# Gated cross-attention with gathered position embeddings and routed LoRA feed-forward layer

A Trainium2 kernel in raw Bass, and a series of changes to it. Each change is traced through the code, then its result is given.

The kernel first computes position products for all row groups in a hop phase, stores them to `hop_dram`, and then runs 32 batch rounds. A batch round is split into a prepare part, an attention part and a feed-forward part, and one loop body runs these for three neighbouring rounds (`rp`, `ra`, `rf`), stepping `h` over `NH + 1` slots on every engine. Each engine has its own program; a `Stage` numbers an engine's steps on one semaphore, starts two rounds ahead, and `done` gives the value that another engine waits for. Transfers have their own semaphores that rise by 16 each, such as `xr_loaded`, `a_stored` and `out_stored`. Output tiles alternate between two buffers `out_tile[0]` and `out_tile[1]`: the vector engine writes one, the sync program stores it.

## The inputs

The reference program's inputs, by name, type and shape:

~~~text
x: float32 [32, 512, 512]
ctx_1024: float32 [32, 512, 512]
itok_SxS2_0_2016: int32 [512, 512]
L0_xattn_igate_w: float32 [8, 1536]
L0_xattn_igate_b: float32 [8]
L0_xattn_fgate_w: float32 [8, 1536]
L0_xattn_fgate_b: float32 [8]
L0_xattn_rpe: float32 [2017, 512]
L0_xattn_ln_w: float32 [512]
L0_xattn_ln_b: float32 [512]
L0_ffn_base_w: float32 [512, 512]
L0_ffn_base_b: float32 [512]
L0_ffn_gate_w: float32 [10, 512]
L0_ffn_lora_A: float32 [8, 16, 512]
L0_ffn_lora_B: float32 [8, 512, 16]
~~~

## The kernel

This version passes the check below. Parts that the changes do not touch are left out, as marked.

~~~python
from contextlib import ExitStack
import concourse.bass as bass
from concourse import mybir
P = 128
F32 = mybir.dt.float32
I32 = mybir.dt.int32
U32 = mybir.dt.uint32
ALU = mybir.AluOpType
ACT = mybir.ActivationFunctionType
AX_X = mybir.AxisListType.X
BANK = 512
LN_EPS = 1e-5
NORM_EPS = 1e-6
ROUTE_SCALING = 2.0
class Stage:
    BEFORE = 2
    def __init__(self, sem, steps):
        self.sem, self.steps = sem, list(steps)
        self.number = {s: n + 1 for n, s in enumerate(self.steps)}
        self.n = len(self.steps)
        self.at = 0
    def start(self, engine):
        engine.sem_inc(self.sem, self.BEFORE * self.n)
    def step(self, name):
        assert self.steps[self.at % self.n] == name, (name, self.steps[self.at % self.n])
        self.at += 1
        return 1
    def done(self, rnd, name, back=0):
        return rnd * self.n + ((self.BEFORE - back) * self.n + self.number[name])
class Round:
    def __init__(self, k, c):
        self.b, self.par, self.half = k * 2 + c, c % 2, k + c // 2
def build(nc, x, ctxt, hops, igate_w, igate_b, fgate_w, fgate_b, rpe, ln_w, ln_b,
          base_w, base_b, gate_w, lora_A, lora_B, out):
    B, S, DIM = x.shape
    NH = igate_w.shape[0]
    DH = DIM // NH
    KT = DIM // P
    ST = S // P
    E_ALL = gate_w.shape[0]
    E, RANK = lora_A.shape[0], lora_A.shape[1]
    ER = E * RANK
    HPT = P // DH
    assert HPT == 2 and ER == P and B * HPT * 2 == P and ST == 4 and KT == 4
    VG = P // B
    SEG_GROUPS = P // VG
    GROUPS = S // VG
    FG = 32
    GR = FG + NH
    Q_OFF = {3: 0, 0: 512, 2: 640, 1: 1024}
    K_OFF = {0: 0, 1: 512, 3: 896, 2: 1024}
    K_BANKS = [[0], [1, 3], [2]]
    CAUSAL = P * ST * (ST + 1) // 2
    with ExitStack() as ctx:
        def sem(name):
            return ctx.enter_context(nc.semaphore(name))
        psum = ctx.enter_context(nc.psum_tensor("psum", [P, 8 * BANK], F32))
        ARENA = 51900
        arena = ctx.enter_context(nc.sbuf_tensor("arena", [P, ARENA], F32))
        top = [0]
        def place(n):
            top[0] += n
            assert top[0] <= ARENA, top[0]
            return arena[:, top[0] - n:top[0]]
        def bank(n, width=BANK):
            return psum[:, n * BANK:n * BANK + width]
# ... lines 67 to 80 left out
        fg_b = place(1)
        after_constants = top[0]
        hopsT = place(ST * S).rearrange("p (t v) -> p t v", t=ST)
        x_group = [place(DIM) for _ in range(2)]
# ... lines 85 to 89 left out
        rowsT = [place(KT * S).rearrange("p (k m) -> p k m", k=KT) for _ in range(2)]
        after_hops_small = top[0]
        hop_out = [place(2 * VG * S) for _ in range(2)]
        top[0] = after_hops_small
        hops_raw = place(ST * S)
        base_raw = place(KT * DIM).rearrange("p (t d) -> p t d", t=KT)
# ... lines 96 to 99 left out
        mgate_sum = place(DIM)
        top[0] = after_constants
        xq = [place(DIM) for _ in range(2)]
        xq_norm = place(DIM)
# ... lines 104 to 108 left out
        a_all = place(NH * S).rearrange("p (h s) -> p h s", h=NH)
        hop_in = [place(CAUSAL) for _ in range(2)]
        scores = [place(CAUSAL) for _ in range(2)]
        decay = [place(CAUSAL) for _ in range(2)]
        scoresT = [place(CAUSAL) for _ in range(3)]
        attT = place(S)
        att = [place(ST * DIM).rearrange("p (t h d) -> p t h d", t=ST, h=NH) for _ in range(2)]
        x_res = [place(DIM) for _ in range(2)]
        att_c = place(DIM).rearrange("p (h d) -> p h d", h=NH)
        att_sq = place(DIM).rearrange("p (h d) -> p h d", h=NH)
        x1 = [place(DIM) for _ in range(2)]
        x1_b = [place(DIM) for _ in range(2)]
        ffn_x = place(DIM)
        ffn_xT = place(DIM).rearrange("p (k s) -> p k s", k=KT)
        mixT = place(P)
        mix = place(P)
        out_tile = [place(DIM) for _ in range(2)]
        g_z, g_m, g_l, g_c, g_a = [place(S) for _ in range(5)]
        g_rows = place(S)
        statT = [place(ST * GR).rearrange("p (t g) -> p t g", t=ST) for _ in range(2)]
        row_sum = place(ST * NH).rearrange("p (t h) -> p t h", t=ST)
        rden = place(ST * NH).rearrange("p (t h) -> p t h", t=ST)
        head_mu = place(NH)
        head_rs = place(NH)
        f_stats = place(16)
        logits = place(E_ALL)
        probs = place(E_ALL)
        route = place(64)
        print("arena", top[0])
        hop_dram = [nc.dram_tensor(f"hop_products_{s}", (NH * B, P, P * (s + 1)), F32).ap() for s in range(ST)]
        a_dram = nc.dram_tensor("gate_rows", (B, NH, S), F32).ap()
        weights_loaded = sem("weights_loaded")
        gate_rows_zero = sem("gate_rows_zero")
        mgates_loaded = sem("mgates_loaded")
        pool_setup = sem("pool_setup")
        dve_setup = sem("dve_setup")
        pe_setup = sem("pe_setup")
        passed = {e: sem(f"waits_passed_{e}") for e in ("dve", "pool")}
        setup_evac = sem("setup_evac")
        x_group_loaded = [sem(f"x_group_loaded{i}") for i in range(2)]
        hop_stored = [sem(f"hop_stored{i}") for i in range(2)]
        dve_q = Stage(sem("dve_q"), ["stats", "mean", "norm"])
        pe_q = Stage(sem("pe_q"), ["turn"])
        act_q = Stage(sem("act_q"), ["ln", "rstd", "lo", "hi"])
        gathered = [[sem(f"gathered{s}_{v}") for v in range(VG)] for s in range(ST)]
        def hop_order(nmt):
            tiles = [("turn", v, t) for v in range(VG) for t in range(nmt)]
            order = tiles[:2 * nmt]
            for v in range(VG):
                order.append(("prod", v))
                if v + 2 < VG:
                    order += tiles[(v + 2) * nmt:(v + 3) * nmt]
            return order
        def evacuated_by(nmt, step, part):
            return step[0] == "prod" or (step[1] * nmt + step[2]) % 2 == part
        pe_h, dve_h, act_h, pool_h = [], [], [], []
        for s in range(ST):
# ... lines 166 to 171 left out
        ctx_loaded = [sem(f"ctx_loaded{i}") for i in range(2)]
        a_stored = sem("a_stored")
        a_loaded = [sem(f"a_loaded{h}") for h in range(NH)]
        tiles = range(ST)
# ... lines 176 to 213 left out
        LAYER = [0, 1, 3, 5]
        NORM = [1, 2, 4, 6]
        ROUTE = [2, 3, 5, 7]
        BASE = [3, 4, 6, 8]
        xr_loaded = [sem(f"xr_loaded{i}") for i in range(2)]
        out_stored = [sem(f"out_stored{i}") for i in range(2)]
        dve_f_steps, act_f_steps, pe_f_steps, pool_f_steps = [], [], [], []
        for h in range(NH + 1):
# ... lines 222 to 243 left out
            for t in r_now:
                dve_f_steps += [(n, t) for n in ("max", "shift", "rsum", "prob", "top", "where", "which", "first",
                                                 "both", "pick", "guard", "rpick", "weight", "mix")]
                act_f_steps.append(("xT", t))
# ... lines 248 to 258 left out
        def stand_alone(engine, name):
            engine.sem_inc(passed[name], 1)
            passed_total[name] += repeats[0]
        def all_passed(engine, name):
            engine.wait_ge(passed[name], passed_total[name])
# ... lines 264 to 283 left out
        K_SCALE = float(DH) ** -0.5
        jobs.append(([mgate_sum[0:GR, k * P:(k + 1) * P] for k in range(KT)], GR, GR, gate_cT, 1.0 / K_SCALE, True))
        N_WEIGHTS = 16 * 10
        block = ctx.enter_context(nc.Block())
        def segment_over(engine, s):
            if s:
                for stages in (pe_h, dve_h, act_h, pool_h):
                    last = stages[s - 1]
                    engine.wait_ge(last.sem, last.done(SEG_GROUPS - 1, last.steps[-1]))
        def hops_over(engine):
            segment_over(engine, ST)
            for i in range(2):
                engine.wait_ge(hop_stored[i], 32 * (GROUPS // 2 + 1))
            engine.wait_ge(dve_q.sem, dve_q.done(GROUPS - 1, "norm"))
            engine.wait_ge(pe_q.sem, pe_q.done(GROUPS - 1, "turn"))
            engine.wait_ge(act_q.sem, act_q.done(GROUPS - 1, "hi"))
# ... lines 300 to 310 left out
        def rounds(run):
            def body(k, c, which):
                run(Round(k, c + 1) if "p" in which else None, Round(k, c) if "a" in which else None,
                    Round(k, c - 1) if "f" in which else None)
            return body
        def batch_loop(engine, run):
            body = rounds(run)
            body(0, -1, "p")
            body(0, 0, "pa")
            repeats[0] = B // 2 - 1
            with engine.Fori(0, repeats[0]) as k:
                body(k, 1, "paf")
                body(k, 2, "paf")
            repeats[0] = 1
            body(0, B - 1, "af")
            body(0, B, "f")
        def hop_copy(engine, copy, stages, s, g, k, par, o, part):
            nmt = s + 1
            stage = stages[s]
            engine.wait_ge(pe_h[s].sem, pe_h[s].done(g, o))
            v = o[1]
            if o[0] == "turn":
                n = v * nmt + o[2]
                engine.wait_ge(pe_h[s].sem, pe_h[s].done(g, ("prod", (v - 2) % VG), 1 if v < 2 else 0))
                copy(rowsT[v % 2][:, :, o[2] * P:(o[2] + 1) * P],
                     bank(1 + n % 2).rearrange("p (k m) -> p k m", k=KT)).then_inc(stage.sem, stage.step(o))
            else:
                if v == 0:
                    engine.wait_ge(hop_stored[par], k * 32 + (SEG_GROUPS // 2 * s + 1) * 32)
                i = 1 - part
                width = P * nmt
                lo = (i * VG + v) * width
                copy(hop_out[par][:, lo:lo + width], bank(3 + 2 * (v % 2) + i, width)).then_inc(
                    stage.sem, stage.step(o))
        @block.sync
        def _(sp):
            for i in range(2):
                sp.sem_inc(hop_stored[i], 32)
            sp.dma_start(hops_raw.bitcast(I32).rearrange("p (t m) -> p t m", t=ST),
                         hops.rearrange("(t p) m -> p t m", p=P)).then_inc(weights_loaded, 16)
            sp.dma_start(base_raw, base_o).then_inc(weights_loaded, 16)
            sp.dma_start(lora_a_raw, lora_A.rearrange("e r d -> (e r) d")).then_inc(weights_loaded, 16)
            sp.dma_start(gate_raw[0:E_ALL, :], gate_w[:, :]).then_inc(weights_loaded, 16)
            for t in range(KT):
                sp.dma_start(lora_b_raw[:, t, :, :],
                             lora_B.rearrange("e (t o) r -> t o e r", t=KT)[t]).then_inc(weights_loaded, 16)
            sp.dma_start(ln_w1, ln_w.partition_broadcast(P)).then_inc(weights_loaded, 16)
            sp.dma_start(ln_b_all, ln_b.partition_broadcast(P)).then_inc(weights_loaded, 16)
            sp.wait_ge(gate_rows_zero, 1)
            for dst, src in ((mgate_raw[0:NH, :], igate_w[:, :]), (mgate_raw[FG:GR, :], fgate_w[:, :]),
                             (ig_b[0:NH, :], igate_b.rearrange("(h o) -> h o", o=1)),
                             (fg_b[FG:GR, :], fgate_b.rearrange("(h o) -> h o", o=1)),
                             (base_b_all, base_b.partition_broadcast(P))):
                sp.dma_start(dst, src).then_inc(mgates_loaded, 16)
            def load_group(par, g):
                for v in range(VG):
                    sp.dma_start(x_group[par][v * B:(v + 1) * B, :], x_groups[g, v, :, :]).then_inc(
                        x_group_loaded[par], 16)
            load_group(0, 0)
            load_group(1, 1)
            sp.wait_ge(setup_evac, len(jobs))
            def hop_body(s, k, last):
                width = VG * P * (s + 1)
                for par in range(2):
                    g = k * 2 + par
                    if not last:
                        gg = g + SEG_GROUPS * s
                        sp.wait_ge(dve_q.sem, dve_q.done(gg, "norm"))
                        load_group(par, gg + 2)
                    sp.wait_ge(dve_h[s].sem, dve_h[s].done(g, ("prod", VG - 1)))
                    sp.wait_ge(act_h[s].sem, act_h[s].done(g, ("prod", VG - 1)))
                    for i in range(2):
                        sp.dma_start(hop_store[s][i, g, :, :],
                                     hop_out[par][:, i * width:(i + 1) * width]).then_inc(hop_stored[par], 16)
            hop_segments(sp, hop_body)
            hops_over(sp)
            def load_xq(r, t):
                sp.wait_ge(dve_p.sem, dve_p.done(r.b, ("norm", (t - 2) % ST), 1 if t < 2 else 0))
                sp.dma_start(xq[t % 2], x_tiles[r.b, t, :, :]).then_inc(xq_loaded[t % 2], 16)
            def load_hop(r, h):
                sp.wait_ge(dve_a.sem, dve_a.done(r.b, ("add", (h - 2) % NH), 1 if h < 2 else 0))
                for i in range(ST):
                    sp.dma_start(hop_in[h % 2][:, Q_OFF[i]:Q_OFF[i] + P * (i + 1)],
                                 hop_load[i][h, r.b, :, :]).then_inc(hop_loaded[h % 2], 16)
            def load_a(r, h):
                sp.wait_ge(act_a.sem, act_a.done(r.b, ("exp", h), 1))
                if h == 0:
                    sp.wait_ge(a_stored, r.b * 16 + 16)
                sp.dma_start(a_all[:, h, :], a_dram[r.b, h, :].partition_broadcast(P)).then_inc(a_loaded[h], 16)
            def run(rp, ra, rf):
                if rp:
                    sp.wait_ge(pe_a.sem, pe_a.done(rp.b, ("pv", 3), 2))
                    sp.dma_start(ctx_raw[rp.par], ctx_tiles[rp.b, :, :, :]).then_inc(ctx_loaded[rp.par], 16)
                for h in range(NH + 1):
                    if ra and h < NH - 1:
                        load_hop(ra, h + 1)
                    if rp and h == NH - 1:
                        load_hop(rp, 0)
                    if rp and h < ST:
                        load_xq(rp, h)
                    if rp and h == 6:
                        sp.wait_ge(dve_p.sem, dve_p.done(rp.b, "a"))
                        sp.dma_start(a_dram[rp.b, :, :], g_a[0:NH, :]).then_inc(a_stored, 16)
                    if rp and h == 7:
                        for i in range(NH - 1):
                            load_a(rp, i)
                    if rp and h == 8:
                        load_a(rp, NH - 1)
                    for t in tiles:
                        if rf and LAYER[t] == h:
                            sp.wait_ge(dve_f.sem, dve_f.done(rf.b, ("x1", (t - 2) % ST), 1 if t < 2 else 0))
                            sp.dma_start(x_res[t % 2], x_tiles[rf.b, t, :, :]).then_inc(xr_loaded[t % 2], 16)
                    for t in tiles:
                        if rf and BASE[t] == h:
                            sp.wait_ge(dve_f.sem, dve_f.done(rf.b, ("out", t)))
                            sp.dma_start(out_tiles[rf.b, t, :, :], out_tile[t % 2]).then_inc(out_stored[t % 2], 16)
            batch_loop(sp, run)
            for i in range(2):
                sp.wait_ge(out_stored[i], 16 * (2 * B))
        @block.gpsimd
        def _(pool):
            for s in range(ST):
                pool_h[s].start(pool)
            for st in (pool_p, pool_a, pool_f):
                st.start(pool)
            nc.gpsimd.memset(ident, 0.0).then_inc(pool_setup, 1)
            pool.wait_ge(pool_setup, 1)
            nc.gpsimd.affine_select(out=ident, in_=ident, compare_op=ALU.not_equal, fill=1.0, base=0,
                                    pattern=[[-1, P]], channel_multiplier=1).then_inc(pool_setup, 1)
            nc.gpsimd.memset(head_mask, 1.0).then_inc(pool_setup, 1)
            pool.wait_ge(pool_setup, 3)
            nc.gpsimd.affine_select(out=head_mask[:, 0:1], in_=head_mask[:, 0:1], compare_op=ALU.is_ge, fill=0.0,
                                    base=DH - 1, pattern=[[0, 1]], channel_multiplier=-1)
            nc.gpsimd.affine_select(out=head_mask[:, 1:2], in_=head_mask[:, 1:2], compare_op=ALU.is_ge, fill=0.0,
                                    base=-DH, pattern=[[0, 1]], channel_multiplier=1).then_inc(pool_setup, 1)
            nc.gpsimd.iota(experts.bitcast(I32), pattern=[[1, E_ALL]], base=0,
                           channel_multiplier=0).then_inc(pool_setup, 1)
            pool.wait_ge(pool_setup, 5)
            pool.wait_ge(setup_evac, len(jobs))
            def hop_body(s, k, last):
                nmt = s + 1
                for par in range(2):
                    g = k * 2 + par
                    here = index[par][:, 0:nmt * VG].rearrange("p (t v) -> p t v", t=nmt)
                    groups = hopsT.bitcast(I32).rearrange("p t (g v) -> p g t v", v=VG)
                    pool.wait_ge(pe_h[s].sem, pe_h[s].done(g, ("turn", VG - 1, nmt - 1), 2))
                    stand_alone(pool, "pool")
# ... lines 458 to 460 left out
                    for v in range(VG):
                        pool.wait_ge(pe_h[s].sem, pe_h[s].done(g, ("turn", v, nmt - 1), 1))
                        stand_alone(pool, "pool")
                        for t in range(nmt):
                            nc.gpsimd.indirect_dma_start(
                                out=rows[v][:, t, :], out_offset=None, in_=rpe[:, :],
                                in_offset=bass.IndirectOffsetOnAxis(ap=here[:, t, v:v + 1].bitcast(U32), axis=0),
                            ).then_inc(gathered[s][v], 16)
            hop_segments(pool, hop_body)
            hops_over(pool)
            def run(rp, ra, rf):
                for h in range(NH + 1):
# ... lines 473 to 504 left out
                    for k, at in enumerate((5, 6, 7, 8)):
                        if rp and h == at:
# ... lines 507 to 509 left out
                            for e in range(HPT):
                                last = nc.gpsimd.tensor_scalar(q_padT[:, k, e, :], qT[:, k, :], head_mask[:, e:e + 1],
                                                               None, ALU.mult)
                            last.then_inc(pool_p.sem, pool_p.step(("pad", k)))
            batch_loop(pool, run)
            all_passed(pool, "pool")
        @block.scalar
        def _(act):
            def rstd(stage, rnd, ln, power, dst, variance, scale=1.0):
                nc.scalar.activation(dst, variance, ACT.Ln, bias=eps_col, scale=scale).then_inc(
                    stage.sem, stage.step(ln))
                act.wait_ge(stage.sem, stage.done(rnd, ln))
                nc.scalar.activation(dst, dst, ACT.Exp, scale=-0.5).then_inc(stage.sem, stage.step(power))
# ... lines 523 to 529 left out
            def queries(par, g):
                stats(g)
                turned(par, g)
            def stats(g):
                act.wait_ge(dve_q.sem, dve_q.done(g, "mean"))
                rstd(act_q, g, "ln", "rstd", x_stats[:, 7:8], x_stats[:, 7:8])
            def turned(par, g):
                act.wait_ge(pe_q.sem, pe_q.done(g, "turn"))
                src = bank(0).rearrange("p (k b) -> p k b", b=B)
                dst = q_diag[par].rearrange("p (k e b) -> p k e b", e=2, b=B)
                for e, name in enumerate(("lo", "hi")):
                    rows_e = slice(e * DH, (e + 1) * DH)
                    nc.scalar.copy(dst[rows_e, :, e, :], src[rows_e]).then_inc(act_q.sem, act_q.step(name))
            act.wait_ge(dve_setup, 4)
            queries(0, 0)
            def hop_body(s, k, last):
                nmt = s + 1
                for par in range(2):
                    g = k * 2 + par
                    for o in hop_order(nmt):
                        ahead = g + (SEG_GROUPS * s + 1)
                        if o == ("prod", 1) and not (last and par):
                            stats(ahead)
                        if o == ("prod", VG - 2) and not (last and par):
                            act.wait_ge(pe_h[s].sem, pe_h[s].done(g, ("prod", VG - 1), 1))
                            turned(1 - par, ahead)
# ... lines 556 to 559 left out
            def run(rp, ra, rf):
# ... lines 561 to 573 left out
                def gates():
                    act.wait_ge(dve_p.sem, dve_p.done(rp.b, "abs"))
                    nc.scalar.activation(g_l[0:NH, :], g_l[0:NH, :], ACT.Exp, scale=-1.0).then_inc(
                        act_p.sem, act_p.step("exp"))
                    act.wait_ge(act_p.sem, act_p.done(rp.b, "exp"))
                    nc.scalar.activation(g_l[0:NH, :], g_l[0:NH, :], ACT.Ln, bias=1.0).then_inc(
                        act_p.sem, act_p.step("ln"))
                def floors():
                    act.wait_ge(dve_p.sem, dve_p.done(rp.b, "maxlog"))
                    nc.scalar.activation(g_rows[FG:GR, :], g_c[0:NH, :], ACT.Exp, scale=-1.0).then_inc(
                        act_p.sem, act_p.step("floor"))
                for h in range(NH + 1):
# ... lines 586 to 641 left out
                    if ra:
                        p = {3: 0, 5: 1, 7: 2, 8: 3}.get(h)
                        if p is not None:
                            act.wait_ge(pe_a.sem, pe_a.done(ra.b, ("pv", p)))
                            nc.scalar.copy(attT, bank(5)).then_inc(act_a.sem, act_a.step(("att", p)))
# ... lines 647 to 663 left out
        def _(dve):
# ... lines 665 to 679 left out
            nc.vector.tensor_tensor(mgate_sum[0:GR, :], mgate_raw[0:GR, DIM:2 * DIM], mgate_raw[0:GR, 2 * DIM:3 * DIM],
                                    ALU.add).then_inc(dve_setup, 1)
            nc.vector.tensor_scalar(ln_w1, ln_w1, 1.0, None, ALU.add).then_inc(dve_setup, 1)
            nc.vector.tensor_copy(experts, experts.bitcast(I32)).then_inc(dve_setup, 1)
            for n, (srcs, rows_in, cols, dst, scale, split) in enumerate(jobs):
                dve.wait_ge(pe_setup, n + 1)
                src = bank(n % 8, len(srcs) * cols)
                if split:
                    src = src.rearrange("p (k c) -> p k c", k=len(srcs))
                nc.vector.tensor_scalar(dst, src, scale, None, ALU.mult).then_inc(setup_evac, 1)
            dve.wait_ge(setup_evac, len(jobs))
            def query_stats(par, g, half):
                dve.wait_ge(x_group_loaded[par], half * 64 + 64)
                nc.vector.bn_stats(x_stats[:, 0:6], x_group[par]).then_inc(dve_q.sem, dve_q.step("stats"))
                dve.wait_ge(dve_q.sem, dve_q.done(g, "stats"))
                stand_alone(dve, "dve")
                nc.vector.bn_aggr(x_stats[:, 6:8], x_stats[:, 0:6]).then_inc(dve_q.sem, dve_q.step("mean"))
            def query_norm(par, g):
                dve.wait_ge(act_q.sem, act_q.done(g, "rstd"))
                dve.wait_ge(pe_q.sem, pe_q.done(g, "turn", 1))
                nc.vector.tensor_scalar(x_norm, x_group[par], x_stats[:, 6:7], x_stats[:, 7:8], ALU.subtract,
                                        ALU.mult).then_inc(dve_q.sem, dve_q.step("norm"))
            query_stats(0, 0, 0)
            query_norm(0, 0)
            def hop_body(s, k, last):
                nmt = s + 1
                for par in range(2):
                    g = k * 2 + par
                    ahead = g + (SEG_GROUPS * s + 1)
                    for o in hop_order(nmt):
                        if evacuated_by(nmt, o, 0):
                            hop_copy(dve, nc.vector.tensor_copy, dve_h, s, g, k, par, o, 0)
                        if o == ("prod", 0) and not (last and par):
                            query_stats(1 - par, ahead, k + (SEG_GROUPS // 2 * s + par))
                        if o == ("prod", 1) and not (last and par):
                            query_norm(1 - par, ahead)
            hop_segments(dve, hop_body)
# ... lines 717 to 719 left out
            def run(rp, ra, rf):
                def stats_query(t):
                    st = xq_stats[t % 2]
                    dve.wait_ge(xq_loaded[t % 2], rp.b * 32 + 16 * (t // 2 + 1))
                    nc.vector.bn_stats(st[:, 0:6], xq[t % 2]).then_inc(dve_p.sem, dve_p.step(("stats", t)))
                    dve.wait_ge(dve_p.sem, dve_p.done(rp.b, ("stats", t)))
                    stand_alone(dve, "dve")
                    nc.vector.bn_aggr(st[:, 6:8], st[:, 0:6]).then_inc(dve_p.sem, dve_p.step(("mean", t)))
                def norm_query(t):
                    st = xq_stats[t % 2]
                    dve.wait_ge(act_p.sem, act_p.done(rp.b, ("rstd", t)))
                    dve.wait_ge(pe_p.sem, pe_p.done(rp.b, ("x", (t - 1) % ST), 1 if t < 1 else 0))
                    nc.vector.tensor_scalar(xq_norm, xq[t % 2], st[:, 6:7], st[:, 7:8], ALU.subtract,
                                            ALU.mult).then_inc(dve_p.sem, dve_p.step(("norm", t)))
                def gates_1():
                    dve.wait_ge(pe_p.sem, pe_p.done(rp.b, "gates"))
                    G = bank(6)
                    nc.vector.tensor_scalar(g_z[0:NH, :], G[FG:GR, :], fg_b[FG:GR, :], None, ALU.add).then_inc(
                        dve_p.sem, dve_p.step("z"))
                    dve.wait_ge(dve_p.sem, dve_p.done(rp.b, "z"))
                    nc.vector.scalar_tensor_tensor(g_l[0:NH, :], g_z[0:NH, :], -1.0, g_z[0:NH, :], ALU.mult,
                                                   ALU.max).then_inc(
                        dve_p.sem, dve_p.step("abs"))
                    nc.vector.tensor_scalar(g_m[0:NH, :], g_z[0:NH, :], 0.0, None, ALU.min).then_inc(
                        dve_p.sem, dve_p.step("min"))
                def gates_2():
                    G = bank(6)
                    dve.wait_ge(act_p.sem, act_p.done(rp.b, "ln"))
                    dve.wait_ge(dve_p.sem, dve_p.done(rp.b, "min"))
                    nc.vector.tensor_tensor(g_m[0:NH, :], g_m[0:NH, :], g_l[0:NH, :], ALU.subtract).then_inc(
                        dve_p.sem, dve_p.step("logf"))
                    dve.wait_ge(dve_p.sem, dve_p.done(rp.b, "logf"))
                    dve.wait_ge(act_p.sem, act_p.done(rp.b, "floor", 1))
                    nc.vector.tensor_tensor_scan(g_c[0:NH, :], one[0:NH, :].to_broadcast([NH, S]), g_m[0:NH, :], 0.0, ALU.mult,
                                                 ALU.add).then_inc(dve_p.sem, dve_p.step("cum"))
                    dve.wait_ge(dve_p.sem, dve_p.done(rp.b, "cum"))
                    if not isinstance(rp.b, int) or rp.b:
                        dve.wait_ge(a_stored, rp.b * 16)
                    nc.vector.scalar_tensor_tensor(g_a[0:NH, :], G[0:NH, :], ig_b[0:NH, :], g_c[0:NH, :], ALU.add,
                                                   ALU.subtract).then_inc(dve_p.sem, dve_p.step("a"))
                    dve.wait_ge(dve_p.sem, dve_p.done(rp.b, "a"))
                    nc.vector.tensor_tensor_scan(g_z[0:NH, :], g_a[0:NH, :], g_a[0:NH, :], -3.0e38, ALU.max,
                                                 ALU.max).then_inc(dve_p.sem, dve_p.step("cmax"))
                    dve.wait_ge(dve_p.sem, dve_p.done(rp.b, "cmax"))
                    dve.wait_ge(pe_p.sem, pe_p.done(rp.b, "stats", 1))
                    nc.vector.tensor_scalar(g_rows[0:NH, :], g_z[0:NH, :], -1.0, None, ALU.mult).then_inc(
                        dve_p.sem, dve_p.step("neg"))
                    nc.vector.tensor_tensor(g_c[0:NH, :], g_c[0:NH, :], g_z[0:NH, :], ALU.add).then_inc(
                        dve_p.sem, dve_p.step("maxlog"))
                def head_out(p):
                    dve.wait_ge(pe_a.sem, pe_a.done(ra.b, ("back", p)))
                    dve.wait_ge(dve_a.sem, dve_a.done(ra.b, ("rden", p)))
                    dve.wait_ge(pool_f.sem, pool_f.done(ra.b, ("center", ST - 1), 2))
                    dve.wait_ge(dve_f.sem, dve_f.done(ra.b, ("sum", ST - 1), 2))
                    src = bank(5).rearrange("p (t h d) -> p t h d", t=ST, h=2)
                    nc.vector.tensor_tensor(att[ra.par][:, :, 2 * p:2 * p + 2, :], src,
                                            rden[:, :, 2 * p:2 * p + 2].unsqueeze(3).to_broadcast([P, ST, 2, DH]),
                                            ALU.mult).then_inc(dve_a.sem, dve_a.step(("att", p)))
                for h in range(NH + 1):
                    if ra and h < NH:
                        b = h % 2
                        dve.wait_ge(pe_a.sem, pe_a.done(ra.b, ("qk", h)))
                        dve.wait_ge(hop_loaded[b], ra.b * (64 * NH // 2) + 64 * (h // 2 + 1))
                        dve.wait_ge(pe_a.sem, pe_a.done(ra.b, ("turn", (h - 2) % NH, 2), 1 if h < 2 else 0))
                        nc.vector.tensor_tensor(scores[b], psum[:, 0:CAUSAL], hop_in[b], ALU.add).then_inc(
                            dve_a.sem, dve_a.step(("add", h)))
# ... lines 786 to 795 left out
                    for t in tiles:
                        if rf and LAYER[t] == h:
# ... lines 798 to 801 left out
                            dve.wait_ge(dve_f.sem, dve_f.done(rf.b, ("sum", t)))
                            nc.vector.tensor_scalar(head_mu, head_mu, -1.0 / DH, None, ALU.mult).then_inc(
                                dve_f.sem, dve_f.step(("mu", t)))
                    if ra and h < NH:
# ... lines 806 to 813 left out
                        if h % 2:
# ... lines 815 to 825 left out
                            dve.wait_ge(dve_a.sem, dve_a.done(ra.b, ("abs", p)))
                            nc.vector.tensor_scalar(rden[:, :, two], rden[:, :, two], NORM_EPS, None,
                                                    ALU.add).then_inc(dve_a.sem, dve_a.step(("eps", p)))
                            dve.wait_ge(dve_a.sem, dve_a.done(ra.b, ("eps", p)))
                            nc.vector.reciprocal(rden[:, :, two], rden[:, :, two]).then_inc(
                                dve_a.sem, dve_a.step(("rden", p)))
                    for t in tiles:
                        if rf and NORM[t] == h:
                            i = t % 2
                            dve.wait_ge(pool_f.sem, pool_f.done(rf.b, ("weight", t)))
                            dve.wait_ge(pool_f.sem, pool_f.done(rf.b, ("x1_b", (t - 2) % ST), 1 if t < 2 else 0))
                            nc.vector.tensor_tensor(x1[i], att_c.rearrange("p h d -> p (h d)"), x_res[i],
                                                    ALU.add).then_inc(dve_f.sem, dve_f.step(("x1", t)))
                            dve.wait_ge(dve_f.sem, dve_f.done(rf.b, ("x1", t)))
                            nc.vector.bn_stats(f_stats[:, 0:6], x1[i]).then_inc(dve_f.sem, dve_f.step(("stats", t)))
                            dve.wait_ge(dve_f.sem, dve_f.done(rf.b, ("stats", t)))
                            stand_alone(dve, "dve")
                            nc.vector.bn_aggr(f_stats[:, 6:8], f_stats[:, 0:6]).then_inc(
                                dve_f.sem, dve_f.step(("mean", t)))
                    for t in tiles:
                        if rf and LAYER[t] == h:
                            dve.wait_ge(act_f.sem, act_f.done(rf.b, ("square", t)))
                            dve.wait_ge(pool_f.sem, pool_f.done(rf.b, ("scale", (t - 1) % ST), 1 if t < 1 else 0))
                            nc.vector.tensor_reduce(head_rs, att_sq, AX_X, ALU.add).then_inc(
                                dve_f.sem, dve_f.step(("sq_sum", t)))
                    for t in tiles:
                        if rf and BASE[t] == h:
                            i = t % 2
                            dve.wait_ge(pe_f.sem, pe_f.done(rf.b, ("base", t)))
                            dve.wait_ge(pool_f.sem, pool_f.done(rf.b, ("x1_b", t)))
                            dve.wait_ge(out_stored[i], rf.b * 32 + 16 * (t // 2))
                            nc.vector.tensor_tensor(out_tile[i], bank(7), x1_b[i], ALU.add).then_inc(
                                dve_f.sem, dve_f.step(("out", t)))
                    if rp and h < ST:
                        stats_query(h)
                    for t in tiles:
                        if rf and ROUTE[t] == h:
                            router(rf, t)
                    if ra:
                        for p in {4: [0], 6: [1], 8: [2, 3]}.get(h, []):
                            head_out(p)
                    if rp and h == 5:
                        gates_1()
            def router(rf, t):
                Z = bank(7)[:, 0:ER + E_ALL]
                mx, se, rse, den, dz, rd = (route[:, c:c + 1] for c in range(6))
                top8, where8, which = route[:, 8:16], route[:, 16:24].bitcast(U32), route[:, 24:26]
                picked, mask, weight = route[:, 28:28 + E_ALL], route[:, 40:40 + E_ALL], route[:, 52:52 + E]
                def then(name):
                    dve.wait_ge(dve_f.sem, dve_f.done(rf.b, (name, t)))
                dve.wait_ge(pe_f.sem, pe_f.done(rf.b, ("route", t)))
                nc.vector.tensor_reduce(mx, Z[:, ER:ER + E_ALL], AX_X, ALU.max).then_inc(
                    dve_f.sem, dve_f.step(("max", t)))
                then("max")
                nc.vector.tensor_scalar(logits, Z[:, ER:ER + E_ALL], mx, None, ALU.subtract).then_inc(
                    dve_f.sem, dve_f.step(("shift", t)))
                dve.wait_ge(act_f.sem, act_f.done(rf.b, ("exp", t)))
                nc.vector.reciprocal(rse, se).then_inc(dve_f.sem, dve_f.step(("rsum", t)))
                then("rsum")
                nc.vector.tensor_scalar(probs, probs, rse, None, ALU.mult).then_inc(dve_f.sem, dve_f.step(("prob", t)))
                then("prob")
                stand_alone(dve, "dve")
                nc.vector.max(top8, probs).then_inc(dve_f.sem, dve_f.step(("top", t)))
                then("top")
                stand_alone(dve, "dve")
                nc.vector.max_index(where8, top8, probs).then_inc(dve_f.sem, dve_f.step(("where", t)))
                then("where")
                nc.vector.tensor_copy(which, where8[:, 0:2]).then_inc(dve_f.sem, dve_f.step(("which", t)))
                then("which")
                nc.vector.tensor_scalar(mask, experts, which[:, 0:1], None, ALU.is_equal).then_inc(
                    dve_f.sem, dve_f.step(("first", t)))
                then("first")
                nc.vector.scalar_tensor_tensor(picked, experts, which[:, 1:2], mask, ALU.is_equal, ALU.add).then_inc(
                    dve_f.sem, dve_f.step(("both", t)))
                then("both")
                nc.vector.tensor_tensor_reduce(weight, probs[:, 0:E], picked[:, 0:E], 1.0, 0.0, ALU.mult, ALU.add,
                                               den).then_inc(dve_f.sem, dve_f.step(("pick", t)))
                then("pick")
                nc.vector.scalar_tensor_tensor(dz, den, 0.0, den, ALU.is_le, ALU.add).then_inc(
                    dve_f.sem, dve_f.step(("guard", t)))
                then("guard")
                nc.vector.reciprocal(rd, dz).then_inc(dve_f.sem, dve_f.step(("rpick", t)))
                then("rpick")
                nc.vector.tensor_scalar(weight, weight, rd, None, ALU.mult).then_inc(
                    dve_f.sem, dve_f.step(("weight", t)))
                then("weight")
                dve.wait_ge(pe_f.sem, pe_f.done(rf.b, ("mix", (t - 1) % ST), 1 if t < 1 else 0))
                nc.vector.tensor_tensor(mix.rearrange("p (e r) -> p e r", e=E),
                                        Z[:, 0:ER].rearrange("p (e r) -> p e r", e=E),
                                        weight.unsqueeze(2).to_broadcast([P, E, RANK]), ALU.mult).then_inc(
                    dve_f.sem, dve_f.step(("mix", t)))
# ... lines 917 to 919 left out
        def _(pe):
# ... lines 921 to 935 left out
            def queries(g):
                pe.wait_ge(dve_q.sem, dve_q.done(g, "norm"))
                pe.wait_ge(act_q.sem, act_q.done(g, "hi", 1))
                for k in range(KT):
                    last = nc.tensor.transpose(bank(0)[:, k * P:(k + 1) * P], x_norm[:, k * P:(k + 1) * P], ident)
                last.then_inc(pe_q.sem, pe_q.step("turn"))
            queries(0)
            def hop_body(s, k, last_body):
                nmt = s + 1
                def copied(g, steps):
                    for part, stages in ((0, dve_h), (1, act_h)):
                        own = [o for o in steps if evacuated_by(nmt, (o[0], o[1] % VG, *o[2:]), part)]
                        if own:
                            o = own[-1]
                            pe.wait_ge(stages[s].sem, stages[s].done(g, (o[0], o[1] % VG, *o[2:]), int(o[1] < 0)))
                for par in range(2):
                    g = k * 2 + par
                    for o in hop_order(nmt):
# ... lines 954 to 962 left out
                        else:
                            if v == VG - 2 and not (last_body and par):
                                queries(g + (SEG_GROUPS * s + 1))
                            if v == 0:
# ... lines 967 to 1004 left out
                def gate_stats():
                    pe.wait_ge(dve_p.sem, dve_p.done(rp.b, "maxlog"))
                    pe.wait_ge(act_p.sem, act_p.done(rp.b, "floor"))
                    for t in tiles:
                        last = nc.tensor.transpose(bank(6)[:, t * P:(t + 1) * P], g_rows[:, t * P:(t + 1) * P], ident)
                    last.then_inc(pe_p.sem, pe_p.step("stats"))
# ... lines 1011 to 1023 left out
                def values_back(p):
                    pe.wait_ge(act_a.sem, act_a.done(ra.b, ("att", p)))
                    for i in range(ST):
                        last = nc.tensor.transpose(bank(5)[:, i * P:(i + 1) * P], attT[:, i * P:(i + 1) * P], ident)
                    last.then_inc(pe_a.sem, pe_a.step(("back", p)))
# ... lines 1029 to 1101 left out
_INS = ['x', 'ctx_1024', 'itok_SxS2_0_2016', 'L0_xattn_igate_w', 'L0_xattn_igate_b', 'L0_xattn_fgate_w',
        'L0_xattn_fgate_b', 'L0_xattn_rpe', 'L0_xattn_ln_w', 'L0_xattn_ln_b', 'L0_ffn_base_w', 'L0_ffn_base_b',
        'L0_ffn_gate_w', 'L0_ffn_lora_A', 'L0_ffn_lora_B']
_OUTS = [((32, 512, 512), 'float32')]
def kernel(**inputs):
# ... lines 1107 to 1112 left out
    for name in _INS:
        a = _np.ascontiguousarray(inputs[name])
        arrays[f"in_{name}_dram"] = a
        args.append(nc.dram_tensor(f"in_{name}_dram", a.shape, _mybir.dt.from_np(a.dtype), kind="ExternalInput").ap())
    for i, (shape, dtype) in enumerate(_OUTS):
        dt = _mybir.dt.from_np(_np.dtype(dtype))
        args.append(nc.dram_tensor(f"out_{i}_dram", shape, dt, kind="ExternalOutput").ap())
# ... lines 1120 to 1123 left out
~~~

## The check

Each version is built for the chip and then run in the instruction-level simulator with its race detector on. The run must end, and the outputs must be finite and agree with the reference within bounds. A version can fail by a data race (a PSUM bank conflict among them), a semaphore race, a deadlock, NaN or inf, wrong values, a read of memory that it has not written, or a refusal by the build. The simulator fills memory that was never written with NaN and refuses most reads of bytes that still belong to an earlier tile.

## Change 1, to the kernel above

~~~diff
--- before.py
+++ after.py
@@ -346,6 +346,7 @@
         def _(sp):
             for i in range(2):
                 sp.sem_inc(hop_stored[i], 32)
+                sp.sem_inc(out_stored[i], 32)
             sp.dma_start(hops_raw.bitcast(I32).rearrange("p (t m) -> p t m", t=ST),
                          hops.rearrange("(t p) m -> p t m", p=P)).then_inc(weights_loaded, 16)
             sp.dma_start(base_raw, base_o).then_inc(weights_loaded, 16)
@@ -426,7 +427,7 @@
                             sp.dma_start(out_tiles[rf.b, t, :, :], out_tile[t % 2]).then_inc(out_stored[t % 2], 16)
             batch_loop(sp, run)
             for i in range(2):
-                sp.wait_ge(out_stored[i], 16 * (2 * B))
+                sp.wait_ge(out_stored[i], 16 * (2 * B) + 32)
         @block.gpsimd
         def _(pool):
             for s in range(ST):
~~~

The change adds 32 to each `out_stored[i]` at the start of the sync program and raises the sync program's closing wait on it by 32. Two things are to be checked: whether the vector engine's wait on `out_stored[i]` still implies that the previous store from `out_tile[i]` has finished before it is overwritten, and whether the closing wait is reached only after every output store has landed.

Each round stores two tiles per parity, so the write of tile `t` in round `rf.b` follows `2 * rf.b + t // 2` stores from `out_tile[i]`, and the vector wait asks for 16 times that number. With 32 added beforehand it passes with two of them unfinished, so alone it does not cover the last store.

The `x_res` loads do. They and the stores are 128-partition transfers on the sync queue, so each uses all 16 engines; the Trainium skill's DMA page says that on one engine's queue a later completion means earlier descriptors have finished reading. The `x1` step reads `x_res`, and in the passing kernel that read is ordered behind its load. For tiles 0 and 1, `x1` of tile 0 runs at `h` 1, and its load follows the previous round's stores. For tiles 2 and 3, `x1` of tile 3 runs at `h` 6 ahead of the `out` code; its load at 5 follows the stores at 3 and 4.

The closing wait asks for 1024 + 32 = 1056, exactly the start value plus 64 stores of 16, so every store has landed.

Verdict: it passes the check.

Result: the version passed the check.

## Change 2, on top of change 1

~~~diff
--- before.py
+++ after.py
@@ -346,7 +346,6 @@
         def _(sp):
             for i in range(2):
                 sp.sem_inc(hop_stored[i], 32)
-                sp.sem_inc(out_stored[i], 32)
             sp.dma_start(hops_raw.bitcast(I32).rearrange("p (t m) -> p t m", t=ST),
                          hops.rearrange("(t p) m -> p t m", p=P)).then_inc(weights_loaded, 16)
             sp.dma_start(base_raw, base_o).then_inc(weights_loaded, 16)
@@ -358,6 +357,7 @@
             sp.dma_start(ln_w1, ln_w.partition_broadcast(P)).then_inc(weights_loaded, 16)
             sp.dma_start(ln_b_all, ln_b.partition_broadcast(P)).then_inc(weights_loaded, 16)
             sp.wait_ge(gate_rows_zero, 1)
+            n = 0
             for dst, src in ((mgate_raw[0:NH, :], igate_w[:, :]), (mgate_raw[FG:GR, :], fgate_w[:, :]),
                              (ig_b[0:NH, :], igate_b.rearrange("(h o) -> h o", o=1)),
                              (fg_b[FG:GR, :], fgate_b.rearrange("(h o) -> h o", o=1)),
@@ -854,7 +854,7 @@
                             i = t % 2
                             dve.wait_ge(pe_f.sem, pe_f.done(rf.b, ("base", t)))
                             dve.wait_ge(pool_f.sem, pool_f.done(rf.b, ("x1_b", t)))
-                            dve.wait_ge(out_stored[i], rf.b * 32 + 16 * (t // 2))
+                            dve.wait_ge(out_stored[i], rf.b * 32 + 16 * (t // 2) + 32)
                             nc.vector.tensor_tensor(out_tile[i], bank(7), x1_b[i], ALU.add).then_inc(
                                 dve_f.sem, dve_f.step(("out", t)))
                     if rp and h < ST:
~~~

The change removes the initial increment of 32 on `out_stored[i]`, adds 32 to the vector engine's wait before it writes `out_tile[i]`, and assigns `n = 0` in the sync program. Two things are to be checked: whether the increments made before each vector wait can reach its threshold, and whether the closing wait for `16 * (2 * B) + 32` is matched by the total of the stores.

With the `sem_inc` gone, `out_stored[i]` starts at 0 and rises by 16 with each output store. The first feed-forward round is `rf.b` = 0, in the first pass of the batch loop. At `h` = `BASE[0]` = 3 the vector engine reaches tile 0 with `i` = 0, and its threshold is 0 * 32 + 16 * 0 + 32 = 32.

The sync program's first store from `out_tile[0]` stands behind `sp.wait_ge(dve_f.sem, dve_f.done(rf.b, ("out", t)))`, and that step is the increment of the very `tensor_tensor` that the vector engine is holding back. The next store to this semaphore is tile 2 at `h` 6, later in the same sync program. So `out_stored[0]` stays at 0: the vector engine waits for a store, the store waits for the vector engine's `out` step, and neither moves.

The closing wait is a second fault. It asks for 16 * 64 + 32 = 1056, and 64 stores give 1024. It stands at the end of the sync program, so the circle in round 0 is met first. The name `n` plays no part in either count. The kernel deadlocks.

Verdict: it deadlocks.

Result: the version deadlocked.

~~~text
DeadlockException: Deadlock detected!
simulate(): machine quiescent with 15 timeline(s) still parked — deadlock:
  Core 0: DVE waits for SP, SP waits for DVE.
  The program has branches, so an instruction said to be still to come may never run.
  Core 0: DVE is stuck at I-6231 (TensorTensor, kernel.py:858): out_stored0 (Sem173) is 0 and must be >= 32. SP I-793 (DMACopy, kernel.py:427) would add 16, but SP is stuck at it; 7 more instructions would add to it.
  Core 0: SP is stuck at I-793 (DMACopy, kernel.py:427): dve_f (Sem175) is 207 and must be >= 208. DVE I-5901 (TensorReduce, kernel.py:801) adds 1 on each pass of its loop, and DVE is stuck in that loop at I-6231; 351 more instructions would add to it.
  Core 0: PE is stuck at I-9969 (Matmult, kernel.py:1074): dve_f (Sem175) is 207 and must be >= 208. DVE I-5901 (TensorReduce, kern
~~~

## Change 3, on top of change 1

~~~diff
--- before.py
+++ after.py
@@ -134,7 +134,6 @@
         logits = place(E_ALL)
         probs = place(E_ALL)
         route = place(64)
-        print("arena", top[0])
         hop_dram = [nc.dram_tensor(f"hop_products_{s}", (NH * B, P, P * (s + 1)), F32).ap() for s in range(ST)]
         a_dram = nc.dram_tensor("gate_rows", (B, NH, S), F32).ap()
         weights_loaded = sem("weights_loaded")
@@ -754,8 +753,7 @@
                     nc.vector.tensor_tensor_scan(g_c[0:NH, :], one[0:NH, :].to_broadcast([NH, S]), g_m[0:NH, :], 0.0, ALU.mult,
                                                  ALU.add).then_inc(dve_p.sem, dve_p.step("cum"))
                     dve.wait_ge(dve_p.sem, dve_p.done(rp.b, "cum"))
-                    if not isinstance(rp.b, int) or rp.b:
-                        dve.wait_ge(a_stored, rp.b * 16)
+                    dve.wait_ge(a_stored, rp.b * 16)  if not isinstance(rp.b, int) or rp.b else None
                     nc.vector.scalar_tensor_tensor(g_a[0:NH, :], G[0:NH, :], ig_b[0:NH, :], g_c[0:NH, :], ALU.add,
                                                    ALU.subtract).then_inc(dve_p.sem, dve_p.step("a"))
                     dve.wait_ge(dve_p.sem, dve_p.done(rp.b, "a"))
@@ -854,7 +852,7 @@
                             i = t % 2
                             dve.wait_ge(pe_f.sem, pe_f.done(rf.b, ("base", t)))
                             dve.wait_ge(pool_f.sem, pool_f.done(rf.b, ("x1_b", t)))
-                            dve.wait_ge(out_stored[i], rf.b * 32 + 16 * (t // 2))
+                            dve.wait_ge(out_stored[i], rf.b * 32 + 16 * (t // 2) + 32)
                             nc.vector.tensor_tensor(out_tile[i], bank(7), x1_b[i], ALU.add).then_inc(
                                 dve_f.sem, dve_f.step(("out", t)))
                     if rp and h < ST:
~~~

The change adds 32 to the vector engine's wait on `out_stored[i]`, rewrites the guarded wait on `a_stored` as a conditional expression, and drops the arena print. Two things are to be checked: whether the new threshold equals the initial increment plus the earlier stores from `out_tile[i]`, and whether the wait on `a_stored` is still emitted for exactly the same rounds before `g_a` is overwritten.

The sync program adds 32 to `out_stored[i]` before any transfer, and each store from `out_tile[i]` adds 16. Ahead of the write of tile `t` in round `rf.b` stand `2 * rf.b + t // 2` stores of that parity. The new threshold, `rf.b * 32 + 16 * (t // 2) + 32`, is their sum plus the 32: 32 for the first write, 1040 for round 31's tile 3. The next store waits for this write's `out` step, so it cannot fill the count early. The threshold is met exactly when all earlier stores have landed, which is also the point at which the first kernel, with 32 less in both the count and the threshold, lets the write go, so the wait can be reached as it is there. The closing wait of 1056 equals 32 plus 64 stores.

For `a_stored`, the conditional expression evaluates the call only when `not isinstance(rp.b, int) or rp.b` holds. Round 0 has the int 0 and emits nothing; round 1 waits for 16; a loop value is not an int and emits the wait. The call still stands between the wait on `cum` and the write of `g_a`, and `rp.b * 16` counts one 16 for each earlier store of `g_a`. The print only reports `top[0]`.

Verdict: it passes the check.

Result: the version passed the check.

## Change 4, on top of change 1

~~~diff
--- before.py
+++ after.py
@@ -134,7 +134,6 @@
         logits = place(E_ALL)
         probs = place(E_ALL)
         route = place(64)
-        print("arena", top[0])
         hop_dram = [nc.dram_tensor(f"hop_products_{s}", (NH * B, P, P * (s + 1)), F32).ap() for s in range(ST)]
         a_dram = nc.dram_tensor("gate_rows", (B, NH, S), F32).ap()
         weights_loaded = sem("weights_loaded")
@@ -854,7 +853,7 @@
                             i = t % 2
                             dve.wait_ge(pe_f.sem, pe_f.done(rf.b, ("base", t)))
                             dve.wait_ge(pool_f.sem, pool_f.done(rf.b, ("x1_b", t)))
-                            dve.wait_ge(out_stored[i], rf.b * 32 + 16 * (t // 2))
+                            dve.wait_ge(out_stored[i], rf.b * 32 + 16 * (t // 2) + 32)
                             nc.vector.tensor_tensor(out_tile[i], bank(7), x1_b[i], ALU.add).then_inc(
                                 dve_f.sem, dve_f.step(("out", t)))
                     if rp and h < ST:
~~~

The change adds 32 to the vector engine's wait on `out_stored[i]` before it writes `out_tile[i]` and drops the arena print. Two things are to be checked: whether the new threshold matches the initial increment plus the stores already issued from `out_tile[i]`, so that it can be reached, and whether passing it implies that the last store from that buffer has finished reading.

In the version it starts from, the sync program raises `out_stored[i]` to 32 before its first transfer. Tiles 0 and 2 of a round are stored on parity 0, tiles 1 and 3 on parity 1, 16 each. In round 0 the writes of tiles 0 and 1 now ask for 32, which is there from the start; tiles 2 and 3 ask for 48, which is 32 plus one store. Round 1 begins at 64, which is 32 plus two stores. The pattern holds up to 31 * 32 + 16 + 32 = 1040 for tile 3 of round 31, with 63 stores before it. Each of those waits for an earlier `out` step, and count and threshold both stand 32 above those of the first kernel, which passes, so every threshold can be reached.

The store that follows a write waits for `dve_f.done(rf.b, ("out", t))`, so when the vector engine waits, only the initial 32 and earlier stores of that parity can have added to the semaphore. The threshold equals the 32 plus the full total of those stores. The Trainium skill's DMA page says that the full 16 of a transfer means all its data has landed, so the last store has finished reading `out_tile[i]`. The closing wait of 1056 still equals 32 plus 64 stores, and the dropped print reserves nothing in the arena.

Verdict: it passes the check.

Result: the version passed the check.
